# Tap-product expansion moved from fp32 to split fp16 halves: product, split, transpose and selection-matmul pipeline

A Trainium2 kernel in raw Bass, reviewed for correctness before it was run.

## The reference

~~~python
import numpy as np
import jax
import jax.numpy as jnp
def _softmax(x, axis=-1):
    return jax.nn.softmax(x, axis=axis)
def _gelu(x):
    return jax.nn.gelu(x, approximate=True)
def _silu(x):
    return jax.nn.silu(x)
def _sigmoid(x):
    return jax.nn.sigmoid(x)
def _layernorm(x, axis=-1, eps=1e-05):
    m = jnp.mean(x, axis=axis, keepdims=True)
    v = jnp.var(x, axis=axis, keepdims=True)
    return (x - m) / jnp.sqrt(v + eps)
def _scatter_add(tgt, idx, src, axis=0):
    return tgt.at[idx].add(src)
def _segment_sum(src, seg, n):
    return jax.ops.segment_sum(src, seg, n)
kernel_name = 'mk_conv_preact_d2_conv_nchw64_r2_781dd5'
def setup_inputs(seed: int=0):
    np.random.seed(seed)
    _w = jnp.asarray
    def _rec_inputs():
        import jax
        import jax.numpy as jnp
        _gk = jax.random.key(seed)
        x = -0.000125 + 0.9999 * jax.random.normal(jax.random.fold_in(_gk, 1), (8, 32, 128, 128), jnp.float32)
        return x
    x = _rec_inputs()
    def _L0_conv_setup():
        import jax, jax.numpy as jnp
        import numpy as np
        B, C, O, H, W = (8, 32, 32, 128, 128)
        MX, MY = (16, 16)
        key = jax.random.key(seed)
        ks = jax.random.split(key, 7)
        scale = 1.0 / (C * O)
        return {'x': jax.random.normal(ks[0], (B, C, H, W), dtype=jnp.float32), 'w_x_r': scale * jax.random.normal(ks[1], (C, O, MX), dtype=jnp.float32), 'w_x_i': scale * jax.random.normal(ks[2], (C, O, MX), dtype=jnp.float32), 'w_y_r': scale * jax.random.normal(ks[3], (C, O, MY), dtype=jnp.float32), 'w_y_i': scale * jax.random.normal(ks[4], (C, O, MY), dtype=jnp.float32), 'mix_w': jax.random.normal(ks[5], (O, C), dtype=jnp.float32) * (1.0 / np.sqrt(C)), 'mix_b': jax.random.normal(ks[6], (O,), dtype=jnp.float32) * 0.01}
    _L0_conv_all = _L0_conv_setup()
    _L0_conv_in = {k: v for k, v in _L0_conv_all.items() if k in ('w_x_r', 'w_x_i', 'w_y_r', 'w_y_i', 'mix_w', 'mix_b')}
    del _L0_conv_all
    def _L1_conv_setup():
        import jax, jax.numpy as jnp
        from jax import lax
        import numpy as np
        B, C, O, H, W = (4, 32, 32, 64, 64)
        K, S, P, D = (3, 1, 1, 1)
        K2 = K * K
        def _bilinear_sample(img, ys, xs):
            Hc, Wc = (img.shape[-2], img.shape[-1])
            y0 = jnp.floor(ys)
            x0 = jnp.floor(xs)
            y1 = y0 + 1.0
            x1 = x0 + 1.0
            wy1 = ys - y0
            wy0 = 1.0 - wy1
            wx1 = xs - x0
            wx0 = 1.0 - wx1
            def gather(yi, xi):
                valid = ((yi >= 0) & (yi <= Hc - 1) & (xi >= 0) & (xi <= Wc - 1)).astype(img.dtype)
                yc = jnp.clip(yi, 0, Hc - 1).astype(jnp.int32)
                xc = jnp.clip(xi, 0, Wc - 1).astype(jnp.int32)
                return img[:, yc, xc] * valid[None]
            return gather(y0, x0) * (wy0 * wx0)[None] + gather(y0, x1) * (wy0 * wx1)[None] + gather(y1, x0) * (wy1 * wx0)[None] + gather(y1, x1) * (wy1 * wx1)[None]
        key = jax.random.key(seed)
        k1, k2, k3, k4 = jax.random.split(key, 4)
        x = jax.random.normal(k1, (B, C, H, W), jnp.float32)
        w_om = jax.random.normal(k2, (3 * K2, C, K, K), jnp.float32) * 0.01
        b_om = jax.random.normal(k3, (3 * K2,), jnp.float32) * 0.01
        stdv = 1.0 / float(np.sqrt(C * K * K))
        weight = jax.random.uniform(k4, (O, C, K, K), jnp.float32, -stdv, stdv)
        bias = jnp.zeros((O,), jnp.float32)
        return {'x': x, 'w_om': w_om, 'b_om': b_om, 'weight': weight, 'bias': bias}
    _L1_conv_all = _L1_conv_setup()
    _L1_conv_in = {k: v for k, v in _L1_conv_all.items() if k in ('w_om', 'b_om', 'weight', 'bias')}
    del _L1_conv_all
    return {'x': x, 'L0_conv_w_x_r': _L0_conv_in['w_x_r'], 'L0_conv_w_x_i': _L0_conv_in['w_x_i'], 'L0_conv_w_y_r': _L0_conv_in['w_y_r'], 'L0_conv_w_y_i': _L0_conv_in['w_y_i'], 'L0_conv_mix_w': _L0_conv_in['mix_w'], 'L0_conv_mix_b': _L0_conv_in['mix_b'], 'L1_conv_w_om': _L1_conv_in['w_om'], 'L1_conv_b_om': _L1_conv_in['b_om'], 'L1_conv_weight': _L1_conv_in['weight'], 'L1_conv_bias': _L1_conv_in['bias']}
def reference(x, L0_conv_w_x_r, L0_conv_w_x_i, L0_conv_w_y_r, L0_conv_w_y_i, L0_conv_mix_w, L0_conv_mix_b, L1_conv_w_om, L1_conv_b_om, L1_conv_weight, L1_conv_bias):
    import jax
    import jax.numpy as jnp
    def _L0_conv_ref(x, w_x_r, w_x_i, w_y_r, w_y_i, mix_w, mix_b):
        import jax, jax.numpy as jnp
        import numpy as np
        B, C, O, H, W = (8, 32, 32, 128, 128)
        MX, MY = (16, 16)
        Bs, Cs, Hs, Ws = x.shape
        ft_x = jnp.fft.rfft(x, axis=2, norm='ortho')
        mx = min(MX, Hs // 2 + 1)
        w_x = (w_x_r[:, :, :mx] + 1j * w_x_i[:, :, :mx]).astype(ft_x.dtype)
        box = jnp.einsum('bcx,cox->box', ft_x[:, :, :mx, :].mean(-1), w_x)
        out_x = jnp.zeros_like(ft_x).at[:, :, :mx, :].set(box[..., None])
        x_x = jnp.fft.irfft(out_x, n=Hs, axis=2, norm='ortho')
        ft_y = jnp.fft.rfft(x, axis=3, norm='ortho')
        my = min(MY, Ws // 2 + 1)
        w_y = (w_y_r[:, :, :my] + 1j * w_y_i[:, :, :my]).astype(ft_y.dtype)
        boy = jnp.einsum('bcy,coy->boy', ft_y[:, :, :, :my].mean(2), w_y)
        out_y = jnp.zeros_like(ft_y).at[:, :, :, :my].set(boy[:, :, None, :])
        x_y = jnp.fft.irfft(out_y, n=Ws, axis=3, norm='ortho')
        mix = jnp.einsum('bchw,oc->bohw', x, mix_w) + mix_b[None, :, None, None]
        return x_x + x_y + mix
    def _L1_conv_ref(x, w_om, b_om, weight, bias):
        import jax, jax.numpy as jnp
        from jax import lax
        import numpy as np
        B, C, O, H, W = (4, 32, 32, 64, 64)
        K, S, P, D = (3, 1, 1, 1)
        K2 = K * K
        def _bilinear_sample(img, ys, xs):
            Hc, Wc = (img.shape[-2], img.shape[-1])
            y0 = jnp.floor(ys)
            x0 = jnp.floor(xs)
            y1 = y0 + 1.0
            x1 = x0 + 1.0
            wy1 = ys - y0
            wy0 = 1.0 - wy1
            wx1 = xs - x0
            wx0 = 1.0 - wx1
            def gather(yi, xi):
                valid = ((yi >= 0) & (yi <= Hc - 1) & (xi >= 0) & (xi <= Wc - 1)).astype(img.dtype)
                yc = jnp.clip(yi, 0, Hc - 1).astype(jnp.int32)
                xc = jnp.clip(xi, 0, Wc - 1).astype(jnp.int32)
                return img[:, yc, xc] * valid[None]
            return gather(y0, x0) * (wy0 * wx0)[None] + gather(y0, x1) * (wy0 * wx1)[None] + gather(y1, x0) * (wy1 * wx0)[None] + gather(y1, x1) * (wy1 * wx1)[None]
        om = lax.conv_general_dilated(x, w_om, window_strides=(S, S), padding=[(P, P), (P, P)], rhs_dilation=(D, D), dimension_numbers=('NCHW', 'OIHW', 'NCHW')) + b_om[None, :, None, None]
        Ho, Wo = (om.shape[2], om.shape[3])
        off = om[:, :2 * K2].reshape(-1, K2, 2, Ho, Wo)
        mask = jax.nn.sigmoid(om[:, 2 * K2:])
        dy = off[:, :, 0]
        dx = off[:, :, 1]
        ky, kx = jnp.meshgrid(jnp.arange(K), jnp.arange(K), indexing='ij')
        ky = ky.reshape(-1).astype(x.dtype)
        kx = kx.reshape(-1).astype(x.dtype)
        base_y = (jnp.arange(Ho) * S - P).astype(x.dtype)
        base_x = (jnp.arange(Wo) * S - P).astype(x.dtype)
        ys = dy + (ky * D)[None, :, None, None] + base_y[None, None, :, None]
        xs = dx + (kx * D)[None, :, None, None] + base_x[None, None, None, :]
        vals = jax.vmap(_bilinear_sample)(x, ys, xs)
        vals = vals * mask[:, None]
        Oc = weight.shape[0]
        out = jnp.einsum('bckhw,ock->bohw', vals, weight.reshape(Oc, -1, K2))
        return out + bias[None, :, None, None]
    def _gn(v, G=32, eps=1e-05):
        B_, C_, H_, W_ = v.shape
        g = v.reshape(B_, G, C_ // G, H_, W_)
        m = jnp.mean(g, axis=(2, 3, 4), keepdims=True)
        s = jnp.var(g, axis=(2, 3, 4), keepdims=True)
        return ((g - m) / jnp.sqrt(s + eps)).reshape(v.shape)
    def _ln_c(v, eps=1e-06):
        m = jnp.mean(v, axis=1, keepdims=True)
        s = jnp.var(v, axis=1, keepdims=True)
        return (v - m) / jnp.sqrt(s + eps)
    def _ln_t(v, eps=1e-05):
        m = jnp.mean(v, axis=-1, keepdims=True)
        s = jnp.var(v, axis=-1, keepdims=True)
        return (v - m) / jnp.sqrt(s + eps)
    def _to_tokens(v):
        B_, C_, H_, W_ = v.shape
        return v.reshape(B_, C_, H_ * W_).transpose(0, 2, 1)
    def _from_tokens(t, like):
        B_, C_, H_, W_ = like.shape
        return t.transpose(0, 2, 1).reshape(B_, C_, H_, W_)
    x = x + _L0_conv_ref(_gn(x), L0_conv_w_x_r, L0_conv_w_x_i, L0_conv_w_y_r, L0_conv_w_y_i, L0_conv_mix_w, L0_conv_mix_b)
    x = x + _L1_conv_ref(_gn(x), L1_conv_w_om, L1_conv_b_om, L1_conv_weight, L1_conv_bias)
    return x
_drawn_inputs = setup_inputs
def setup_inputs(seed=0):
    import zlib
    import numpy as np
    out = dict(_drawn_inputs(seed))
    spreads = {'L1_conv_bias': (0.0, 0.1)}
    factors = {'L0_conv_w_x_r': 200.0,
     'L0_conv_w_x_i': 200.0,
     'L0_conv_w_y_r': 200.0,
     'L0_conv_w_y_i': 200.0,
     'L0_conv_mix_b': 6.885,
     'L1_conv_b_om': 25.741}
    for name, (base, spread) in spreads.items():
        noise = np.random.default_rng([zlib.crc32(name.encode()), seed]).standard_normal(out[name].shape)
        drawn = base * np.exp(spread * noise) if base else spread * noise
        out[name] = jnp.asarray(drawn.astype(out[name].dtype))
    for name, factor in factors.items():
        out[name] = (out[name] * factor).astype(out[name].dtype)
    return out
~~~

## The kernel before

This version passed the check below.

Parts that the change does not touch are left out, as marked.

~~~python
import concourse.bass as bass
from concourse import mybir
from contextlib import ExitStack
fp32 = mybir.dt.float32
fp16 = mybir.dt.float16
i32 = mybir.dt.int32
u32 = mybir.dt.uint32
ALU = mybir.AluOpType
ACT = mybir.ActivationFunctionType
AX = mybir.AxisListType
C = 32
H = W = 128
IPG = 4
P = IPG * C
HW = H * W
MODES = 16
KS = 3
TAPS = KS * KS
REACH = 2
NSH = 2 * REACH + 1
REG_R, REG_C = 8, 16
TILE_R, TILE_C = 2, 8
TOP, LEFT = 3, 4
PADR = TOP + H + TOP
PADC = LEFT + W + LEFT
NT = W // TILE_C
NPAIR = H // TILE_R
PX = TILE_R * W
OMC = 3 * TAPS
OMG = IPG * C
SQ = NSH * NSH
BLK = 32
QUADS = P // BLK
ROUNDS = KS * TILE_R
RB = IPG * KS
RPX = RB * BLK
RW = QUADS * RPX
SLOT = IPG * NT
YXM = 3 * ROUNDS // TILE_R * RB
VGROUPS = [(0, 1, 2), (3, 4, 5), (6, 7, 8), (9, 10, 11), (12, 13), (14, 15)]
TAPC = TAPS * TILE_R * TILE_C
OM_AT, OMT_AT, CONV_AT = 0, 1, 4
T_AT = (1, 2, 3, 5)
HATS_AT = 2
V_ACT = (1, 1, 1, 0, 1, 1)
UNROLL = 2
NV2 = IPG * KS
BN_EPS = 1e-5
XCH = 512
NXC = HW // XCH
RPC = XCH // W
LOADS = 8
XHR = 8
def v_count(act, gi):
    return sum(1 for a in V_ACT[:gi] if a == act)
VN = [v_count(0, len(VGROUPS)), v_count(1, len(VGROUPS))]
def build(nc, g_count, x, wxr, wxi, wyr, wyi, mixt, mixb, womt, bom, wct, biasc,
          dft, inv, ident_d, perm, sel, cols, gtab, out):
    ctx = ExitStack()
    with ctx:
        def sb(name, shape, dt=fp32):
            return ctx.enter_context(nc.sbuf_tensor(name, shape, dt))
        def pb(name, shape, dt=fp32):
            return ctx.enter_context(nc.psum_tensor(name, shape, dt))
        def sem(name):
            return ctx.enter_context(nc.semaphore(name))
        x1_d = nc.dram_tensor("x1_scratch", (g_count * P, HW), fp32, kind="Internal").ap()
        xh_d = nc.dram_tensor("xh_scratch", (g_count * P, PADR * PADC), fp32, kind="Internal").ap()
        xt_d = nc.dram_tensor("xt_scratch", (g_count * IPG * HW, C), fp32, kind="Internal").ap()
        AW = ROUNDS * RW
        VW = NT * TAPC
        UW = TILE_R * 2 * TAPS * IPG * NSH
        OMW = IPG * TILE_R * PADC
        sizes = [AW, AW, VW, VW, NT * P, NT * P, 2 * RPX, UW, 2 * UW, 2 * OMW]
        big = sb("big", [P, max(2 * HW, sum(sizes))])
        areas = [big[:, sum(sizes[:i]):sum(sizes[:i + 1])] for i in range(len(sizes))]
        X = [big[:, g * HW:(g + 1) * HW] for g in range(g_count)]
        A, VS, XT = areas[0:2], areas[2:4], areas[4:6]
        PT = areas[6].rearrange("p (s n) -> p s n", s=2)
        U = areas[7].rearrange("p (i m k) -> p i m k", i=TILE_R, k=NSH)
        HT = areas[8].rearrange("p (s i m k) -> p s i m k", s=2, i=TILE_R, k=NSH)
        wino = areas[9].rearrange("p (s b r x) -> p s b r x", s=2, b=IPG, r=TILE_R)
        ident = sb("ident", [P, P])
        dft_s = sb("dft_s", [H, 2 * MODES])
        inv_s = sb("inv_s", [2 * MODES, H])
        wsp = sb("wsp", [C, 4, C * MODES])
        mwb = sb("mwb", [P, P])
        mixb_s = sb("mixb_s", [P, 1])
        wom = sb("wom", [KS * C, KS, C])
        bom_s = sb("bom_s", [OMG, 1])
        wc = sb("wc", [KS * C, KS, C])
        v2 = sb("v2", [KS * C, IPG, KS, PX])
        bias_s = sb("bias_s", [P, 1])
        perm_s = sb("perm_s", [P, P])
        sel_s = sb("sel_s", [P, (TILE_R + KS - 1) * (KS + 1), P])
        cols_s = sb("cols_s", [P, 4 + NSH])
        stats = sb("stats", [P, NXC, 6])
        mv = sb("mv", [P, 2, 2])
        col1 = sb("col1", [P, 2, 8])
        sums = sb("sums", [P, 2, 2, H])
        hats = sb("hats", [P, 2, 2, H])
        rt = sb("rt", [H, 2, 2, P])
        fs = sb("fs", [C, 2, 2, MODES, 3, IPG])
        bx = sb("bx", [C, 2, 2, IPG, 2 * MODES])
        bt = sb("bt", [2 * MODES, 2, 2, P])
        xx = sb("xx", [P, 2, 2, H])
        wm = sb("wm", [P, 2, P])
        strips = sb("strips", [P, PADC // TILE_C, REG_R, TILE_C])
        zero = sb("zero", [P, TOP * PADC])
        win = sb("win", [P, 2, REG_R, PADC])
        stg = win
        x1r = sb("x1r", [P, 2, PX])
        outs = sb("outs", [P, 2, PX])
        om_s = sb("om_s", [P, PX])
        msk = sb("msk", [P, TILE_R, TAPS * IPG])
        reach = sb("reach", [P, TILE_R, 2 * TAPS * IPG])
        prod = sb("prod", [P, 2, RB, BLK])
        flag = sb("flag", [1, 2])
        flag_i = sb("flag_i", [1, 1], i32)
        rmax = sb("rmax", [P, 1])
        at = [0]
        def take(rows, n, dt=fp32):
            t = big[0:rows, at[0]:at[0] + n]
            at[0] += n
            return t if dt == fp32 else t.bitcast(dt)
        g_row = take(P, W)
        g_rowT = take(P, P)
        g_tab = take(P, 2 * TAPS + H)
        g_bom = take(P, OMC)
        g_wom = take(C, TAPS * OMC).rearrange("p (k m) -> p k m", k=TAPS)
        g_wc = take(KS * C, KS * C).rearrange("p (j o) -> p j o", j=KS)
        g_win = take(C, KS * PADC).rearrange("p (r x) -> p r x", r=KS)
# ... lines 133 to 150 left out
        g_out = take(C, W)
        pE = pb("pE", [P, QUADS * 512])
        pD = [pE[:, i * 512:(i + 1) * 512] for i in range(2)]
        pH = [pE[:, i * 512:(i + 1) * 512] for i in range(2, 4)]
# ... lines 155 to 186 left out
        win_ld = [sem(f"win_ld{i}") for i in range(2)]
        wino_ld = [sem(f"wino_ld{i}") for i in range(2)]
        v2_ld = sem("v2_ld")
        x1_ld = [sem(f"x1_ld{i}") for i in range(2)]
        out_st = [sem(f"out_st{i}") for i in range(2)]
        om_done = sem("om_done")
        om_act = sem("om_act")
        omT_done = sem("omT_done")
        sub_done = sem("sub_done")
        reach_done = sem("reach_done")
        msk_done = sem("msk_done")
        abs_done = sem("abs_done")
        lin_done = sem("lin_done")
        hats_done = sem("hats_done")
        prod_done = sem("prod_done")
        pt_done = sem("pt_done")
        e_done = sem("e_done")
        e_act = sem("e_act")
        e_dve = sem("e_dve")
        strips_done = sem("strips_done")
        t_done = sem("t_done")
        xt_done = sem("xt_done")
        v_done = sem("v_done")
        v_act = sem("v_act")
        v_dve = sem("v_dve")
        conv_done = sem("conv_done")
        out_ready = sem("out_ready")
        reach_col = sem("reach_col")
        reach_row = sem("reach_row")
        flag_set = sem("flag_set")
        g_const = sem("g_const")
# ... lines 218 to 226 left out
        OWN = 31
        NCONST = 9
        NBLOCK = 4 * IPG + 2 * KS
        N_XH = H // XHR
        PAIRS = g_count * NPAIR
        LOADROWS = H // LOADS
        LOADCH = NXC // LOADS
        def wait(eng, s, v):
            if not (isinstance(v, int) and v <= 0):
                eng.wait_ge(s, v)
# ... lines 237 to 253 left out
        def expanded(q, r, h):
            src = pE[:, h * 1024:(h + 1) * 1024].rearrange("p (a n) -> p a n", a=2)[:, :, 0:RPX]
            return A[q][:, r * RW + h * (RW // 2):r * RW + (h + 1) * (RW // 2)] \
                .rearrange("p (a n j) -> p a n j", a=2, j=2), src.rearrange("p a (j n) -> p a n j", j=2)
        def rounds(on, N, q, r, ahead):
            if r + ahead < ROUNDS:
                return (N - 1, 1 - q, r + ahead) if on[1] else None
# ... lines 261 to 263 left out
        def _(sp):
# ... lines 265 to 271 left out
            for dst, src in ((dft_s[:, :], dft), (inv_s[:, :], inv),
# ... lines 273 to 277 left out
                             (perm_s[:, :], perm), (sel_s[:, :, :], sel)):
                sp.dma_start(dst, src).then_inc(const_ld, 16)
            for g in range(1, g_count):
                load_images(g)
# ... lines 282 to 311 left out
            def load_window(n, q, place):
                g, local = place(n)
                wait(sp, strips_done, n - 1)
                src = local * (TILE_R * PADC)
                sp.dma_start(win[:, q, :, :].rearrange("p a b -> p (a b)"),
                             xh_d[g * P:(g + 1) * P, bass.ds(src, REG_R * PADC)]).then_inc(win_ld[q], 16)
                wait(sp, om_done, n - 1)
                for ky in range(KS):
                    rows = xh_d[g * P:(g + 1) * P, bass.ds(src + (TOP - 1 + ky) * PADC, TILE_R * PADC)]
                    sp.dma_start(wino[ky * C:(ky + 1) * C, q, :, :, :].rearrange("c b r x -> c b (r x)"),
                                 rows.rearrange("(b c) n -> c b n", b=IPG)).then_inc(wino_ld[q], 16)
            def step(N, q, on, place):
# ... lines 324 to 332 left out
                if on[1]:
                    g, local = place(N - 1)
                    wait(sp, out_ready, N - 2)
                    sp.dma_start(x1r[:, 1 - q, :], x1_d[g * P:(g + 1) * P, bass.ds(local * PX, PX)]) \
                        .then_inc(x1_ld[1 - q], 16)
                if on[2]:
                    sp.wait_ge(v_act, (N - 1) * VN[1])
                    sp.wait_ge(v_dve, (N - 1) * VN[0])
                    wait(sp, conv_done, N - 2)
                    for b in range(IPG):
                        for ky in range(KS):
# ... lines 344 to 351 left out
            with sp.If(far > 0):
# ... lines 353 to 356 left out
                for g in range(g_count):
                    xt_v = xt_d[g * IPG * HW:(g + 1) * IPG * HW, :].rearrange("(i y x) c -> x y i c", i=IPG, y=H)
                    with sp.Fori(0, H) as r:
                        sp.dma_start(g_row, xh_d[g * P:(g + 1) * P, bass.ds(r * PADC + (TOP * PADC + LEFT), W)]) \
                            .then_inc(g_row_ld, 16)
                        sp.wait_ge(g_row_copied, r + (g * H + 1))
                        sp.nop(nofuse=True)
                        sp.dma_start(xt_v[:, bass.ds(r, 1), :, :].rearrange("x y i c -> x (y i) c"),
                                     g_rowT.rearrange("p (i c) -> p i c", i=IPG)).then_inc(g_row_st, 16)
                        sp.wait_ge(g_row_st, (r + (g * H + 1)) * 16)
                        sp.nop(nofuse=True)
                sp.sem_inc(g_ready, 1)
                for i in range(images):
                    m = g_sem[i // IPG]
                    at0 = (i % IPG) * H
                    with sp.Fori(0, H) as y:
                        sp.dma_start(g_win.rearrange("p r x -> p (r x)"),
                                     xh_d[i * C:(i + 1) * C, bass.ds(y * PADC + (TOP - 1) * PADC, KS * PADC)]) \
                            .then_inc(m["load"], 16)
                        sp.dma_start(g_x1, x1_d[i * C:(i + 1) * C, bass.ds(y * W, W)]).then_inc(m["load"], 16)
                        sp.wait_ge(m["out"], y + (at0 + 1))
                        sp.nop(nofuse=True)
                        sp.dma_start(out[i * C:(i + 1) * C, bass.ds(y * W, W)], g_out).then_inc(m["store"], 16)
                        sp.wait_ge(m["store"], (y + (at0 + 1)) * 16)
                        sp.nop(nofuse=True)
        @block.gpsimd
        def _(pool):
            for t in (mwb[:, :], wom[:, :, :], bom_s[:, :], zero[:, :], stg[:, :, :, :],
                      reach[:, :, :], prod[:, :, :, :]):
                last = nc.gpsimd.memset(t, 0.0)
            last.then_inc(zeroed, 1)
            def step(N, q, on, place):
                for r in range(ROUNDS):
                    ahead = rounds(on, N, q, r, 2)
                    if ahead:
                        n, qn, rn = ahead
                        i, ky = rn % TILE_R, rn // TILE_R
                        if rn == 0:
                            pool.wait_ge(hats_done, n + 1)
                        wait(pool, pt_done, n * ROUNDS + rn - 1)
                        pool.nop(nofuse=True)
                        o = ky * RB
                        hy = HT[:, qn, i, o:o + RB, :].rearrange("p m (s o) -> p m s o", o=1)
                        hx = HT[:, qn, i, TAPS * IPG + o:TAPS * IPG + o + RB, :] \
                            .rearrange("p m (o s) -> p m o s", o=1)
                        nc.gpsimd.tensor_tensor(
                            prod[:, rn % 2, :, 0:SQ].rearrange("p m (a b) -> p m a b", a=NSH),
                            hy.to_broadcast([P, RB, NSH, NSH]), hx.to_broadcast([P, RB, NSH, NSH]),
                            ALU.mult).then_inc(prod_done, 1)
                    if on[1] and r == 0:
                        n = N - 1
                        pool.wait_ge(win_ld[1 - q], (n - (1 - q)) * 8 + 16)
                        wait(pool, t_done, n * 4)
                        pool.nop(nofuse=True)
                        nc.gpsimd.tensor_copy(strips[:, :, :, :].rearrange("p s r x -> p r s x"),
                                              win[:, 1 - q, :, :].rearrange("p r (s x) -> p r s x", x=TILE_C))                             .then_inc(strips_done, 1)
                    if on[0] and r == HATS_AT:
                        pool.wait_ge(lin_done, N + 1)
                        pool.wait_ge(msk_done, N + 1)
                        pool.nop(nofuse=True)
                        hy = HT[:, q, :, 0:TAPS * IPG, :]
                        m = msk[:, :, :].rearrange("p i (m o) -> p i m o", o=1)
                        nc.gpsimd.tensor_tensor(hy, hy, m.to_broadcast([P, TILE_R, TAPS * IPG, NSH]),
                                                ALU.mult).then_inc(hats_done, 1)
            steps(pool, step)
            pool.wait_ge(flag_set, 1)
            far = pool.value_load(flag_i[0:1, 0:1], min_val=0, max_val=1)
            with pool.If(far > 0):
                pool.wait_ge(g_ready, 1)
                for i in range(images):
                    m = g_sem[i // IPG]
                    at0 = (i % IPG) * H
                    with pool.Fori(0, H) as y:
                        pool.wait_ge(m["idx"], y + (at0 + 1))
                        pool.nop(nofuse=True)
                        for k in range(4 * TAPS):
                            nc.gpsimd.indirect_dma_start(
                                out=g_val[:, k * C:(k + 1) * C], out_offset=None, in_=xt_d,
                                in_offset=bass.IndirectOffsetOnAxis(ap=g_idx[:, k:k + 1], axis=0)) \
                                .then_inc(g_gather[i][k // TAPS], 16)
                        pool.wait_ge(m["valT"], y + (at0 + 1))
                        pool.nop(nofuse=True)
        @block.scalar
        def _(act):
# ... lines 441 to 455 left out
                deviation(g, 1)
                act.wait_ge(norm1, g + 1)
                first = 0
                if g == 0:
                    for q in range(2):
                        normalize(g, 0, q)
                    first = 1
                with act.Fori(first, N_XH // 2) as j:
                    for q in range(2):
                        act.wait_ge(xh_st[q], (j + g * (N_XH // 2)) * 16)
                        normalize(g, j, q)
            act.wait_ge(x1_st, 16 * LOADS * g_count)
            act.wait_ge(blocks_ld, 16 * NBLOCK)
            def step(N, q, on, place):
                for r in range(ROUNDS):
                    if on[1]:
                        act.wait_ge(e_done, (N - 1) * ROUNDS + (r + 1))
                        if r == 0:
                            wait(act, v_done, (N - 2) * len(VGROUPS))
                        nc.scalar.activation(*expanded(1 - q, r, 0), ACT.Copy).then_inc(e_act, 1)
                    if on[0] and r == OM_AT:
                        act.wait_ge(om_done, N + 1)
                        wait(act, omT_done, N)
                        nc.scalar.activation(
                            om_s[:, :].rearrange("p (i j t) -> p i j t", i=TILE_R, t=NT),
                            pM[:, 0:PX].rearrange("p (i t j) -> p i j t", i=TILE_R, t=NT),
                            ACT.Identity, bias=bom_s[:, 0:1]).then_inc(om_act, 1)
                    if on[0] and r == OMT_AT + 1:
                        u = U.rearrange("p i m k -> p (i m k)")
                        act.wait_ge(sub_done, N + 1)
                        nc.scalar.activation(u, u, ACT.Abs).then_inc(abs_done, 1)
                        act.wait_ge(abs_done, N + 1)
                        wait(act, prod_done, (N - 1) * ROUNDS)
                        nc.scalar.activation(HT[:, q, :, :, :].rearrange("p i m k -> p (i m k)"), u, ACT.Relu,
                                             bias=cols_s[:, 1:2], scale=-1.0).then_inc(lin_done, 1)
                    if on[2] and V_ACT[r]:
                        act.wait_ge(v_done, (N - 2) * len(VGROUPS) + (r + 1))
                        if v_count(1, r) == 0:
                            wait(act, v2_ld, (N - 3) * (16 * NV2))
                        nc.scalar.activation(*evacuate(q, r), ACT.Copy).then_inc(v_act, 1)
                    if on[0] and r == OMT_AT:
                        act.wait_ge(omT_done, N + 1)
                        wait(act, hats_done, N)
                        nc.scalar.activation(
                            msk[:, :, :],
                            pM[:, 0:PX].rearrange("p (i m) -> p i m", i=TILE_R)[:, :, 2 * TAPS * IPG:3 * TAPS * IPG],
                            ACT.Sigmoid).then_inc(msk_done, 1)
                    if on[1] and r in T_AT:
                        k = T_AT.index(r)
                        act.wait_ge(t_done, (N - 1) * 4 + (k + 1))
                        if k == 0:
                            wait(act, v_done, (N - 3) * len(VGROUPS) + len(VGROUPS))
                        nc.scalar.activation(XT[1 - q][:, k * 512:(k + 1) * 512], pR[:, :],
                                             ACT.Copy).then_inc(xt_done, 1)
            steps(act, step)
            act.wait_ge(flag_set, 1)
# ... lines 512 to 520 left out
        def _(dve):
# ... lines 522 to 526 left out
            for g in range(g_count):
                for i in range(LOADS):
                    dve.wait_ge(x_ld[g][i], 16)
                    with dve.Fori(i * LOADCH, (i + 1) * LOADCH) as k:
# ... lines 531 to 533 left out
                        nc.vector.bn_stats(stats[:, bass.ds(k, 1), :].rearrange("p a b -> p (a b)"),
                                           part).then_inc(stats_done, 1)
                dve.wait_ge(stats_done, (g + 1) * NXC)
                nc.vector.bn_aggr(mv[:, g, :], stats[:, :, :].rearrange("p a b -> p (a b)")).then_inc(aggr, 1)
# ... lines 538 to 597 left out
                        last.then_inc(x1_rows, 1)
                        dve.wait_ge(x1_rows, k + (g * NXC + 1))
                        nc.vector.bn_stats(stats[:, bass.ds(k, 1), :].rearrange("p a b -> p (a b)"),
                                           X[g][:, bass.ds(j * (2 * XCH) + q * XCH, XCH)]).then_inc(x1_done, 1)
                dve.wait_ge(x1_done, (g + 1) * NXC)
                dve.wait_ge(sd_done, g_count)
                nc.vector.bn_aggr(mv[:, g, :], stats[:, :, :].rearrange("p a b -> p (a b)")).then_inc(aggr, 1)
                dve.wait_ge(aggr, g_count + g + 1)
                dve.wait_ge(sd_done, g_count + g + 1)
                link(nc.vector.reciprocal(col1[:, g, 6:7], col1[:, g, 5:6]))
                nc.vector.scalar_tensor_tensor(out=col1[:, g, 7:8], in0=mv[:, g, 0:1], scalar=-1.0,
                                               in1=col1[:, g, 6:7], op0=ALU.mult, op1=ALU.mult).then_inc(norm1, 1)
            dve.wait_ge(x1_st, 16 * LOADS * g_count)
            dve.wait_ge(xh_done, N_XH * g_count)
            def turn(n, rn):
                dve.wait_ge(prod_done, n * ROUNDS + (rn + 1))
                wait(dve, e_done, n * ROUNDS + (rn - 1))
                nc.vector.transpose(PT[:, rn % 2, :], prod[:, rn % 2, :, :].rearrange("p m k -> p (m k)")) \
                    .then_inc(pt_done, 1)
            def step(N, q, on, place):
                for r in range(ROUNDS):
                    ahead = rounds(on, N, q, r, 1)
                    if ahead:
                        n, qn, rn = ahead
                        turn(n, rn)
                    if on[1]:
                        dve.wait_ge(e_done, (N - 1) * ROUNDS + (r + 1))
                        if r == 0:
                            wait(dve, v_done, (N - 2) * len(VGROUPS))
                        nc.vector.tensor_copy(*expanded(1 - q, r, 1)).then_inc(e_dve, 1)
                    if on[0] and r == OMT_AT:
                        dve.wait_ge(msk_done, N + 1)
                        wait(dve, lin_done, N)
                        wait(dve, reach_done, N)
                        off = pM[:, 0:PX].rearrange("p (i m) -> p i m", i=TILE_R)[:, :, 0:2 * TAPS * IPG]
                        shape = [P, TILE_R, 2 * TAPS * IPG, NSH]
                        grid = cols_s[:, 4:4 + NSH].rearrange("p (a b k) -> p a b k", a=1, b=1)
                        nc.vector.tensor_tensor(U,
                                                off.rearrange("p i (m o) -> p i m o", o=1).to_broadcast(shape),
                                                grid.to_broadcast(shape), ALU.subtract).then_inc(sub_done, 1)
                    if on[0] and r == HATS_AT:
                        dve.wait_ge(abs_done, N + 1)
                        nc.vector.tensor_tensor(reach[:, :, :], U[:, :, :, REACH], reach[:, :, :],
                                                ALU.max).then_inc(reach_done, 1)
                    if on[2] and not V_ACT[r]:
                        dve.wait_ge(v_done, (N - 2) * len(VGROUPS) + (r + 1))
                        if v_count(0, r) == 0:
                            wait(dve, v2_ld, (N - 3) * (16 * NV2))
                        nc.vector.tensor_copy(*evacuate(q, r)).then_inc(v_dve, 1)
                    if on[3] and r == CONV_AT:
# ... lines 648 to 735 left out
        def _(pe):
            mm = nc.tensor.matmul
            pe.wait_ge(ident_ld, 16)
            for g in range(g_count):
                def add_rows(k, start, stop):
                    return mm(pD[g][:, :], ident[:, :], X[g][:, bass.ds(k * XCH, XCH)], start=start, stop=stop)
                for i in range(LOADS):
# ... lines 743 to 749 left out
                    with pe.Fori(lo, hi) as k:
                        add_rows(k, False, False)
                add_rows(NXC - 1, False, True).then_inc(colsum_done, 1)
            pe.wait_ge(const_ld, 16 * NCONST)
            for g in range(g_count):
# ... lines 755 to 766 left out
            for g in range(g_count):
                pe.wait_ge(fs_done, g + 1)
                for d in range(2):
                    for f in range(MODES):
                        o = ((g * 2 + d) * MODES + f) * 2 * IPG
                        dst = pV[0][0:C, o:o + 2 * IPG]
                        for part in range(2):
                            w = wsp[:, 2 * d + part, :].rearrange("c (o f) -> c o f", f=MODES)[:, :, f]
                            src = fs[:, g, d, f, 1 - part:3 - part, :].rearrange("c a b -> c (a b)")
                            last = mm(dst, w, src, start=(part == 0), stop=(part == 1))
            last.then_inc(box_done, 1)
            pe.wait_ge(bx_done, 1)
# ... lines 779 to 786 left out
            for g in range(g_count):
                for d in range(2):
                    o = (g * 2 + d) * H
                    mm(pM[:, o:o + H], bt[:, g, d, :], inv_s[:, :], start=True, stop=True)
                last = mm(pR[:, g:g + 1], mwb[:, :], col1[:, g, 2:3], start=True, stop=True)
            last.then_inc(inv_done, 1)
            def mix(g, j, q):
                mm(pD[q][:, :], wm[:, g, :], X[g][:, bass.ds(j * (2 * XCH) + q * XCH, XCH)],
                   start=True, stop=True).then_inc(mix_done, 1)
            for g in range(g_count):
                first = 0
                if g == 0:
                    for q in range(2):
                        mix(g, 0, q)
                    first = 1
                with pe.Fori(first, NXC // 2) as j:
                    for q in range(2):
                        pe.wait_ge(x1_rows, j * 2 + (g * NXC + q - 1))
                        mix(g, j, q)
            pe.wait_ge(blocks_ld, 16 * NBLOCK)
            def expand(n, rn):
                pe.wait_ge(pt_done, n * ROUNDS + (rn + 1))
                wait(pe, e_act, n * ROUNDS + rn)
                wait(pe, e_dve, n * ROUNDS + rn)
                i, ky = rn % TILE_R, rn // TILE_R
                for ox in range(KS + 1):
                    slots = [(kx, ox - kx) for kx in range(KS - 1, -1, -1) if 0 <= ox - kx < 2]
                    for u in range(QUADS):
                        part = slice(u * BLK, (u + 1) * BLK)
                        src = PT[part, rn % 2, :].rearrange("p (b m) -> p b m", b=IPG)
                        dst = pE[:, u * 512:u * 512 + RPX]
                        at = [(KS - 1 - kx) * BLK + j * NT for kx, j in slots]
                        to = [j * KS * SLOT + kx * SLOT for kx, j in slots]
                        if len(slots) == 1:
                            rhs = src[:, :, at[0]:at[0] + NT]
                            o = dst[:, to[0]:to[0] + SLOT]
                        else:
                            e = to[1] - to[0]
                            rhs = PT[part, rn % 2, :].rearrange("p (b h m) -> p h b m", b=IPG, h=2)
                            rhs = rhs[:, :, :, at[0]:at[0] + NT]
                            o = dst[:, to[0]:to[0] + 2 * e].rearrange("p (h n) -> p h n", h=2)[:, :, 0:SLOT]
                        last = mm(o, sel_s[part, (i + ky) * (KS + 1) + ox, :], rhs, start=True, stop=True)
                last.then_inc(e_done, 1)
            def step(N, q, on, place):
                for r in range(ROUNDS):
                    if on[1]:
                        expand(N - 1, r)
                    if on[2]:
                        n = N - 2
                        tiles = VGROUPS[r]
                        if r == 0:
                            pe.wait_ge(e_act, n * ROUNDS + ROUNDS)
                            pe.wait_ge(e_dve, n * ROUNDS + ROUNDS)
                            pe.wait_ge(xt_done, n * 4 + 4)
                        before = r - 2 if r >= 2 else len(VGROUPS) - 2 + r
                        a = V_ACT[before]
                        wait(pe, (v_dve, v_act)[a], (n if r >= 2 else n - 1) * VN[a] + v_count(a, before) + 1)
                        av = A[q].rearrange("p (m n j) -> p n m j", n=SLOT, j=2)
                        for t in tiles:
                            o = (t - tiles[0]) * TAPC
                            for b in range(IPG):
                                last = mm(pV[r % 2][b * C:(b + 1) * C, o:o + TAPC],
                                          XT[q][:, t * P + b * C:t * P + (b + 1) * C],
                                          av[:, b * NT + t, :, :], start=True, stop=True)
                        last.then_inc(v_done, 1)
                    if on[0] and r == OM_AT:
                        wait(pe, sub_done, N)
                        wait(pe, msk_done, N)
                        wait(pe, out_ready, N - 3)
                        pe.wait_ge(wino_ld[q], (N - q) * (8 * KS) + 16 * KS)
                        for kx in range(KS):
                            x0 = LEFT - 1 + kx
                            for b in range(IPG):
                                last = mm(pM[b * C:(b + 1) * C, 0:PX], wom[:, kx, :],
                                          wino[0:KS * C, q, b, :, x0:x0 + W],
                                          start=(kx == 0), stop=(kx == KS - 1))
                        last.then_inc(om_done, 1)
                    if on[3] and r == CONV_AT:
                        n = N - 3
                        pe.wait_ge(v2_ld, (n + 1) * (16 * NV2))
                        wait(pe, out_ready, n)
                        if on[0]:
                            pe.wait_ge(sub_done, N + 1)
# ... lines 870 to 884 left out
                    if on[1] and r in T_AT:
                        n = N - 1
                        t4 = T_AT.index(r)
                        wait(pe, xt_done, n * 4 + t4)
                        if t4 == 0:
                            pe.wait_ge(strips_done, n + 1)
# ... lines 891 to 902 left out
            with pe.If(far > 0):
# ... lines 904 to 908 left out
                for i in range(images):
                    m = g_sem[i // IPG]
                    at0 = (i % IPG) * H
                    with pe.Fori(0, H) as y:
                        pe.wait_ge(m["load"], (y + (at0 + 1)) * 32)
                        for t in range(TAPS):
                            ky, kx = divmod(t, KS)
                            x0 = LEFT - 1 + kx
                            last = mm(pR[:, 0:OMC], g_win[:, ky, x0:x0 + W], g_wom[:, t, :],
                                      start=(t == 0), stop=(t == TAPS - 1))
                        last.then_inc(m["om"], 1)
# ... lines 920 to 925 left out
                        for j in range(KS):
                            last = mm(pV[0][0:C, 0:W], g_wc[:, j, :], g_vT[:, j * W:(j + 1) * W],
                                      start=(j == 0), stop=(j == KS - 1))
                        last.then_inc(m["conv"], 1)
def constants():
    import numpy as np
    a = {}
    h = np.arange(H)
    f = np.arange(MODES)
    ang = 2 * np.pi * ((h[:, None] * f[None, :]) % H) / H
    a["dft"] = np.concatenate([np.cos(ang), -np.sin(ang)], 1).astype(np.float32)
    wgt = np.where(f == 0, 1.0, 2.0)[:, None] / H
    a["inv"] = np.concatenate([wgt * np.cos(ang.T), -wgt * np.sin(ang.T)], 0).astype(np.float32)
    a["inv"][MODES] = 0.0
    a["ident"] = np.eye(P, dtype=np.float32)
    cols = np.zeros((P, 4 + NSH), np.float32)
    cols[:, 1] = 1.0
    cols[:, 2] = 3e38
    cols[:, 3] = BN_EPS
    cols[:, 4:] = np.arange(NSH) - REACH
    a["cols"] = cols
    perm = np.zeros((P, P), np.float32)
    for f in range(3):
        for k in range(TAPS):
            ky, kx = divmod(k, KS)
            for b in range(IPG):
                perm[b * C + f * TAPS + k, f * TAPS * IPG + ky * RB + b * KS + KS - 1 - kx] = 1
    a["perm"] = perm
    sel = np.zeros((QUADS, BLK, TILE_R + KS - 1, KS + 1, REG_C // TILE_C, REG_R, TILE_C), np.float32)
    for u in range(QUADS):
        for sy in range(NSH):
            for sx in range(NSH):
                for oy in range(TILE_R + KS - 1):
                    for ox in range(KS + 1):
                        half, col = divmod(2 * u + ox + sx + LEFT - 1 - REACH, TILE_C)
                        sel[u, sy * NSH + sx, oy, ox, half, oy + sy + TOP - 1 - REACH, col] = 1
    a["sel"] = sel.reshape(P, (TILE_R + KS - 1) * (KS + 1), P)
    k = np.arange(TAPS)
    a["gtab"] = np.concatenate([np.broadcast_to(k // KS - 1.0, (P, TAPS)),
                                (k % KS - 1.0)[None, :] + np.arange(W)[:, None],
                                np.broadcast_to(np.arange(H) * 1.0, (P, H))], 1).astype(np.float32)
    return a
def kernel(x, L0_conv_w_x_r, L0_conv_w_x_i, L0_conv_w_y_r, L0_conv_w_y_i, L0_conv_mix_w, L0_conv_mix_b,
           L1_conv_w_om, L1_conv_b_om, L1_conv_weight, L1_conv_bias):
    import numpy as np
    import concourse.bacc as bacc
    from concourse.bass_utils import run_bass_kernel_spmd
    order = list(range(0, 2 * TAPS, 2)) + list(range(1, 2 * TAPS, 2)) + list(range(2 * TAPS, 3 * TAPS))
    arrays = {
        "x": x, "wxr": L0_conv_w_x_r, "wxi": L0_conv_w_x_i, "wyr": L0_conv_w_y_r, "wyi": L0_conv_w_y_i,
        "mixt": np.asarray(L0_conv_mix_w).T, "mixb": np.asarray(L0_conv_mix_b).reshape(C, 1),
        "womt": np.asarray(L1_conv_w_om)[order].reshape(OMC, C, TAPS).transpose(2, 1, 0),
        "bom": np.asarray(L1_conv_b_om)[order].reshape(OMC, 1),
        "wct": np.asarray(L1_conv_weight).reshape(C, C, TAPS).transpose(2, 1, 0),
        "biasc": np.asarray(L1_conv_bias).reshape(C, 1),
    }
    arrays.update({k: v for k, v in constants().items()})
    arrays = {k: np.ascontiguousarray(v) for k, v in arrays.items()}
    n = arrays["x"].shape[0]
    nc = bacc.Bacc("TRN2", target_bir_lowering=False, num_devices=1)
    names = ["x", "wxr", "wxi", "wyr", "wyi", "mixt", "mixb", "womt", "bom", "wct", "biasc",
             "dft", "inv", "ident", "perm", "sel", "cols", "gtab"]
    args = [nc.dram_tensor("in_" + k, arrays[k].shape, mybir.dt.from_np(arrays[k].dtype),
                           kind="ExternalInput").ap() for k in names]
    out = nc.dram_tensor("out", (n * C, HW), fp32, kind="ExternalOutput").ap()
# ... lines 991 to 994 left out
~~~

## The change

The fp32 selection matmuls that expand the bilinear tap products become fp16 matmuls without losing fp32-level accuracy. Each product is split into a rounded fp16 high part, written by ScalarE, and an fp16 remainder, written by GpSimd. The two parts sit in one 32-bit word, so VectorE still transposes a single fp32 tile. TensorE then adds the two halves in PSUM against a one-hot fp16 matrix, and the product stage runs one round earlier to make room for the split.

~~~diff
--- before.py
+++ after.py
@@ -1,4 +1,5 @@
+import itertools
 import concourse.bass as bass
 from concourse import mybir
 from contextlib import ExitStack
 fp32 = mybir.dt.float32
@@ -76,8 +77,9 @@
         areas = [big[:, sum(sizes[:i]):sum(sizes[:i + 1])] for i in range(len(sizes))]
         X = [big[:, g * HW:(g + 1) * HW] for g in range(g_count)]
         A, VS, XT = areas[0:2], areas[2:4], areas[4:6]
         PT = areas[6].rearrange("p (s n) -> p s n", s=2)
+        PH = areas[6].bitcast(fp16).rearrange("p (s n h) -> p s n h", s=2, h=2)
         U = areas[7].rearrange("p (i m k) -> p i m k", i=TILE_R, k=NSH)
         HT = areas[8].rearrange("p (s i m k) -> p s i m k", s=2, i=TILE_R, k=NSH)
         wino = areas[9].rearrange("p (s b r x) -> p s b r x", s=2, b=IPG, r=TILE_R)
         ident = sb("ident", [P, P])
@@ -91,9 +93,9 @@
         wc = sb("wc", [KS * C, KS, C])
         v2 = sb("v2", [KS * C, IPG, KS, PX])
         bias_s = sb("bias_s", [P, 1])
         perm_s = sb("perm_s", [P, P])
-        sel_s = sb("sel_s", [P, (TILE_R + KS - 1) * (KS + 1), P])
+        sel_s = sb("sel_s", [P, (TILE_R + KS - 1) * (KS + 1), P], fp16)
         cols_s = sb("cols_s", [P, 4 + NSH])
         stats = sb("stats", [P, NXC, 6])
         mv = sb("mv", [P, 2, 2])
         col1 = sb("col1", [P, 2, 8])
@@ -113,9 +115,12 @@
         outs = sb("outs", [P, 2, PX])
         om_s = sb("om_s", [P, PX])
         msk = sb("msk", [P, TILE_R, TAPS * IPG])
         reach = sb("reach", [P, TILE_R, 2 * TAPS * IPG])
-        prod = sb("prod", [P, 2, RB, BLK])
+        prod = sb("prod", [P, 2, RB, SQ])
+        halves = sb("halves", [P, 2, RPX])
+        half = halves[:, :, :].rearrange("p s n -> p (s n)").bitcast(fp16) \
+            .rearrange("p (s m k h) -> p s m k h", s=2, m=RB, h=2)
         flag = sb("flag", [1, 2])
         flag_i = sb("flag_i", [1, 1], i32)
         rmax = sb("rmax", [P, 1])
         at = [0]
@@ -198,8 +203,10 @@
         abs_done = sem("abs_done")
         lin_done = sem("lin_done")
         hats_done = sem("hats_done")
         prod_done = sem("prod_done")
+        high_done = sem("high_done")
+        low_done = sem("low_done")
         pt_done = sem("pt_done")
         e_done = sem("e_done")
         e_act = sem("e_act")
         e_dve = sem("e_dve")
@@ -381,29 +388,36 @@
                         sp.nop(nofuse=True)
         @block.gpsimd
         def _(pool):
             for t in (mwb[:, :], wom[:, :, :], bom_s[:, :], zero[:, :], stg[:, :, :, :],
-                      reach[:, :, :], prod[:, :, :, :]):
+                      reach[:, :, :], halves[:, :, :]):
                 last = nc.gpsimd.memset(t, 0.0)
             last.then_inc(zeroed, 1)
             def step(N, q, on, place):
                 for r in range(ROUNDS):
-                    ahead = rounds(on, N, q, r, 2)
+                    ahead = rounds(on, N, q, r, 3)
                     if ahead:
                         n, qn, rn = ahead
                         i, ky = rn % TILE_R, rn // TILE_R
                         if rn == 0:
                             pool.wait_ge(hats_done, n + 1)
-                        wait(pool, pt_done, n * ROUNDS + rn - 1)
+                        wait(pool, high_done, n * ROUNDS + rn - 1)
                         pool.nop(nofuse=True)
                         o = ky * RB
                         hy = HT[:, qn, i, o:o + RB, :].rearrange("p m (s o) -> p m s o", o=1)
                         hx = HT[:, qn, i, TAPS * IPG + o:TAPS * IPG + o + RB, :] \
                             .rearrange("p m (o s) -> p m o s", o=1)
                         nc.gpsimd.tensor_tensor(
-                            prod[:, rn % 2, :, 0:SQ].rearrange("p m (a b) -> p m a b", a=NSH),
+                            prod[:, rn % 2, :, :].rearrange("p m (a b) -> p m a b", a=NSH),
                             hy.to_broadcast([P, RB, NSH, NSH]), hx.to_broadcast([P, RB, NSH, NSH]),
                             ALU.mult).then_inc(prod_done, 1)
+                    ahead = rounds(on, N, q, r, 2)
+                    if ahead:
+                        n, qn, rn = ahead
+                        pool.wait_ge(high_done, n * ROUNDS + rn + 1)
+                        pool.nop(nofuse=True)
+                        nc.gpsimd.tensor_tensor(half[:, rn % 2, :, 0:SQ, 1], prod[:, rn % 2, :, :],
+                                                half[:, rn % 2, :, 0:SQ, 0], ALU.subtract).then_inc(low_done, 1)
                     if on[1] and r == 0:
                         n = N - 1
                         pool.wait_ge(win_ld[1 - q], (n - (1 - q)) * 8 + 16)
                         wait(pool, t_done, n * 4)
@@ -467,8 +481,15 @@
             act.wait_ge(x1_st, 16 * LOADS * g_count)
             act.wait_ge(blocks_ld, 16 * NBLOCK)
             def step(N, q, on, place):
                 for r in range(ROUNDS):
+                    ahead = rounds(on, N, q, r, 2)
+                    if ahead:
+                        n, qn, rn = ahead
+                        act.wait_ge(prod_done, n * ROUNDS + rn + 1)
+                        wait(act, pt_done, n * ROUNDS + rn - 1)
+                        nc.scalar.activation(half[:, rn % 2, :, 0:SQ, 0], prod[:, rn % 2, :, :],
+                                             ACT.Copy).then_inc(high_done, 1)
                     if on[1]:
                         act.wait_ge(e_done, (N - 1) * ROUNDS + (r + 1))
                         if r == 0:
                             wait(act, v_done, (N - 2) * len(VGROUPS))
@@ -609,11 +630,11 @@
                                                in1=col1[:, g, 6:7], op0=ALU.mult, op1=ALU.mult).then_inc(norm1, 1)
             dve.wait_ge(x1_st, 16 * LOADS * g_count)
             dve.wait_ge(xh_done, N_XH * g_count)
             def turn(n, rn):
-                dve.wait_ge(prod_done, n * ROUNDS + (rn + 1))
+                dve.wait_ge(low_done, n * ROUNDS + (rn + 1))
                 wait(dve, e_done, n * ROUNDS + (rn - 1))
-                nc.vector.transpose(PT[:, rn % 2, :], prod[:, rn % 2, :, :].rearrange("p m k -> p (m k)")) \
+                nc.vector.transpose(PT[:, rn % 2, :], halves[:, rn % 2, :]) \
                     .then_inc(pt_done, 1)
             def step(N, q, on, place):
                 for r in range(ROUNDS):
                     ahead = rounds(on, N, q, r, 1)
@@ -810,23 +831,23 @@
                 wait(pe, e_dve, n * ROUNDS + rn)
                 i, ky = rn % TILE_R, rn // TILE_R
                 for ox in range(KS + 1):
                     slots = [(kx, ox - kx) for kx in range(KS - 1, -1, -1) if 0 <= ox - kx < 2]
-                    for u in range(QUADS):
+                    for h, u in itertools.product(range(2), range(QUADS)):
                         part = slice(u * BLK, (u + 1) * BLK)
-                        src = PT[part, rn % 2, :].rearrange("p (b m) -> p b m", b=IPG)
+                        src = PH[part, rn % 2, :, h].rearrange("p (b m) -> p b m", b=IPG)
                         dst = pE[:, u * 512:u * 512 + RPX]
                         at = [(KS - 1 - kx) * BLK + j * NT for kx, j in slots]
                         to = [j * KS * SLOT + kx * SLOT for kx, j in slots]
                         if len(slots) == 1:
                             rhs = src[:, :, at[0]:at[0] + NT]
                             o = dst[:, to[0]:to[0] + SLOT]
                         else:
                             e = to[1] - to[0]
-                            rhs = PT[part, rn % 2, :].rearrange("p (b h m) -> p h b m", b=IPG, h=2)
+                            rhs = PH[part, rn % 2, :, h].rearrange("p (b a m) -> p a b m", b=IPG, a=2)
                             rhs = rhs[:, :, :, at[0]:at[0] + NT]
                             o = dst[:, to[0]:to[0] + 2 * e].rearrange("p (h n) -> p h n", h=2)[:, :, 0:SLOT]
-                        last = mm(o, sel_s[part, (i + ky) * (KS + 1) + ox, :], rhs, start=True, stop=True)
+                        last = mm(o, sel_s[part, (i + ky) * (KS + 1) + ox, :], rhs, start=(h == 0), stop=(h == 1))
                 last.then_inc(e_done, 1)
             def step(N, q, on, place):
                 for r in range(ROUNDS):
                     if on[1]:
@@ -950,9 +971,9 @@
             ky, kx = divmod(k, KS)
             for b in range(IPG):
                 perm[b * C + f * TAPS + k, f * TAPS * IPG + ky * RB + b * KS + KS - 1 - kx] = 1
     a["perm"] = perm
-    sel = np.zeros((QUADS, BLK, TILE_R + KS - 1, KS + 1, REG_C // TILE_C, REG_R, TILE_C), np.float32)
+    sel = np.zeros((QUADS, BLK, TILE_R + KS - 1, KS + 1, REG_C // TILE_C, REG_R, TILE_C), np.float16)
     for u in range(QUADS):
         for sy in range(NSH):
             for sx in range(NSH):
                 for oy in range(TILE_R + KS - 1):
~~~

## The check

The check is the build for the chip, then a run in the instruction-level simulator with its race detector on. The run must end, and the outputs must be finite and agree with the reference within bounds. The ways it can end:

A. it passes
B. a data race: two accesses to the same memory (SBUF, PSUM or DRAM) that nothing orders, a PSUM bank conflict among them
C. a semaphore race: a wait that different increments can meet, or an increment or clear that is not ordered with a wait and can change what the wait sees
D. deadlock or hang: instructions wait on each other for ever, whether the build finds the cycle, the simulator stops, or the run times out
E. NaN or inf turns up in an output or on the way
F. wrong values: finite, but they differ from the reference by more than the check allows
G. a read of memory that was never written or still holds another tile's data, or an access out of bounds
H. the build refuses the kernel: no space, an operand or instruction that the hardware rules do not allow, or a check of the builder such as low-precision accumulation
I. the chip stops the program with an error

## The review, before the run

Let k = n*ROUNDS + rn. The stages are P(k) product on Pool, H(k) high half on ACT, L(k) low half on Pool, T(k) transpose on DVE and X(k) expand on PE.

**Ordering on `halves`.** H(k) overwrites slot k%2 after `wait(act, pt_done, n * ROUNDS + rn - 1)`, so T(k-2) has read it. L(k) waits for `high_done` k+1 and inherits that order. T(k) waits for `low_done` k+1, which implies H(k). H(k+2) waits for T(k), which followed L(k), so L's read of the high half is closed too. The startup memset precedes P(0) on Pool and reaches ACT through `prod_done`. Safe.

**Ordering on `prod`.** H(k) waits for `prod_done` k+1. L(k) reads what Pool wrote, and the path P(k), H(k), L(k) through `prod_done` and `high_done` orders it. P(k+2) overwrites the slot after `wait(pool, high_done, n * ROUNDS + rn - 1)`, which covers ACT's read.

The other reader of that slot is L(k) on Pool itself, and no wait on `low_done` stands between L(k) and P(k+2). Only Pool program order protects this write after read, except at `rn` = 0, where the wait on `hats_done` covers L(k) too. Each Pool core serves the same 16 partitions in both instructions and takes them in order (GPSIMD Engine Reference), so the bytes are safe on the chip. A detector that asked for a semaphore here would object. This is the place that deserves the least trust.

**Deadlock.** In global round G the order is Pool P(G+3), L(G+2); ACT H(G+2), evacuation(G); DVE T(G+1), evacuation(G); PE X(G).
- P(G+3) needs H(G+1), from the previous round.
- H(G+2) needs P(G+2) and T(G), both from the previous round.
- L(G+2) needs H(G+2), which does not wait on this round's Pool work.
- T(G+1) needs L(G+1) and X(G-1). X(G) needs T(G) and evacuation(G-1).

No cycle appears. With lead 3, the first product of item N falls at r=3, and Pool issues the hats at `HATS_AT` = 2, one round earlier. ACT's `lin` at r=2 waits only for the products of items up to N-2. In the first step P starts at r=3, H and L at r=4, T at r=5, so counts start in step. `high_done` and `low_done` each have one incrementing engine.

**PSUM.** For each `ox`, the loop runs h=0 over four banks with start, then h=1 over the same four with stop. A start clears written-bits over the whole bank, not data (PSUM — Partial Sum Buffer). The bank's earlier group has stopped by then, and each `ox` uses its own columns. No two row tiles share a bank. The guards `e_act` and `e_dve` are unchanged.

**Shapes.** `halves` is 2×384 fp32, or 1536 fp16, which equals 2·12·32·2. `PH` gives 384 words per slot with two halves. For `ox` = 1 the starts are 32 and 80, and for `ox` = 2 they are 0 and 48. Both pairs are 48 apart, matching `a=2`, m=48. The extra element stride is 4 bytes and the odd half starts 2-byte aligned.

**Space.** `sel_s` shrinks from 8192 to 4096 bytes per partition. `prod` plus `halves` take 5472 instead of 3072. The net is a saving.

**Uninitialised reads.** `prod` is now 25 wide and fully written. Columns 25–31 of each `halves` block stay zero from the memset.

**dtypes.** `sel` is fp16 in DRAM and SBUF, so its load does not cast. Both matmul operands are fp16. The Pool subtract mixes fp32 and fp16 inputs, which should be accepted. The size-changing `bitcast` acts on a flat contiguous axis.

**Numerics.** Products lie in [0, 1]. The remainder is exact in fp32 before rounding to fp16, leaving an error near 2^-24. The packed word has the small remainder in its upper bits, so it cannot look like NaN. It often looks subnormal: any remainder below 2^-17 gives a zero fp32 exponent. A transpose that flushed subnormals would lose the high part, but a same-dtype transpose should move the bits unchanged.

Chances: A 0.75, B 0.10, C 0.01, D 0.03, E 0.01, F 0.04, G 0.01, H 0.04, I 0.01.

Forecast: A

## The result

The version failed with a data race.

~~~text
RaceCondition: Single-core race (core 0)
WRITE(prod) without proper synchronization with prior op READ(prod) which is Pool instruction #16, but this WRITE is only synchronized with Pool instructions through #14.
Prior Instruction I-1088 :  PL TensorTensor out=[dt.float16@halves_set+1:[[1536, 128], [64, 12], [2, 25]]] in=[dt.float32@prod_set:[[600, 128], [1, 300]], dt.float16@halves_set:[[1536, 128], [64, 12], [2, 25]]] op=AluOpType.subtract  update:S[low_done]++1
Current Instruction I-1091 :  PL TensorTensor out=[dt.float32@prod_set:[[600, 128], [1, 300]]] in=[dt.float32@big_set+28684:[[32768, 128], [1, 60], [0, 5]], dt.float32@big_set+28864:[[32768, 128], [5, 12], [0, 5], [1, 5]]] op=AluOpType.mult  update:S[prod_done]++1
~~~

## The repair

A later version passed the same check. Against the failing version:

~~~diff
--- before.py
+++ after.py
@@ -395,18 +395,19 @@
             def step(N, q, on, place):
                 for r in range(ROUNDS):
                     ahead = rounds(on, N, q, r, 3)
                     if ahead:
                         n, qn, rn = ahead
                         i, ky = rn % TILE_R, rn // TILE_R
                         if rn == 0:
                             pool.wait_ge(hats_done, n + 1)
                         wait(pool, high_done, n * ROUNDS + rn - 1)
+                        wait(pool, low_done, n * ROUNDS + rn - 1)
                         pool.nop(nofuse=True)
                         o = ky * RB
                         hy = HT[:, qn, i, o:o + RB, :].rearrange("p m (s o) -> p m s o", o=1)
                         hx = HT[:, qn, i, TAPS * IPG + o:TAPS * IPG + o + RB, :] \
                             .rearrange("p m (o s) -> p m o s", o=1)
                         nc.gpsimd.tensor_tensor(
                             prod[:, rn % 2, :, :].rearrange("p m (a b) -> p m a b", a=NSH),
                             hy.to_broadcast([P, RB, NSH, NSH]), hx.to_broadcast([P, RB, NSH, NSH]),
                             ALU.mult).then_inc(prod_done, 1)
~~~

## Why

**The fault.** The change gave `prod` a second reader, on Pool itself, without making the next writer wait for it. The new low-half instruction reads the slot: `nc.gpsimd.tensor_tensor(half[:, rn % 2, :, 0:SQ, 1], prod[:, rn % 2, :, :],` and so on, counted by `low_done`. The product two rounds later overwrites that slot after only `wait(pool, high_done, n * ROUNDS + rn - 1)`. That wait covers ScalarE's read of the slot, not Pool's own.

**Which instructions.** The areas before `HT` take 2·9216 + 2·2304 + 2·2048 + 768 + 720 = 28624 words. The current instruction reads `big_set+28684`, which is `HT` + 60, and `big_set+28864`, which is `HT` + 240. With 5 words per `m`, these are m = 12 and m = 36 + 12, at `s` = 0 and `i` = 0. So `ky` = 1 and `rn` = 2: this is the product of round 2, into slot 0. The prior instruction reads `prod` at offset 0 and writes `halves_set+1`, the low half of slot 0.

With leads of 3 and 2, one step issues, for the item it starts:
- r=3: product 0.
- r=4: product 1, then low half 0.
- r=5: product 2, then low half 1.

So low half 0 is the data instruction just before product 2. The two numbers between I-1088 and I-1091 leave room for the wait and the `nop`. The wrap of `rounds` into the next item is in left-out lines, but these numbers agree with it.

**Why no path covers it.** Product 2 waits for `high_done` ≥ n*ROUNDS + 1, which high half 0 meets. High half 0 had waited for product 0. So Pool knows that product 0 finished, but nothing says so of product 1 or low half 0. Low half 0 is #16. If only data instructions are numbered and this is the first item, product 1 is #15 and product 0 is #14, which fits "only synchronized with Pool instructions through #14". The tool does not state how it numbers.

The longer path does not reach far enough either. High half k waits for transpose k-2, which waited for low half k-2. That orders product k+2 after low half k-2, not after low half k. Before the change the only reader of `prod` was the VectorE transpose, and the `pt_done` wait covered it.

**The repair.** The added line is `wait(pool, low_done, n * ROUNDS + rn - 1)`. Only the low-half instruction increments `low_done`, once per round, so for product k the value k-1 means that low halves through k-2 are complete. The last of these is the Pool reader of the slot about to be written. For the first two rounds of the first item the value is at most 0 and the helper skips the wait. The low half waited for stands in an earlier round of Pool's code, so Pool does not block itself.

This supplies a real completion edge and does not hide the pair from the detector. The older `high_done` line is now implied: low half k-2 itself waited for high half k-2. Dropping it should also pass (not run). The fp16 split, the PSUM flags, the layouts and the leads are all unchanged by the repair. Its pass shows that none of them needed a change for this check.

**Not settled.** The message does not say which item the pair belongs to, only that `HT` slot 0 was in use. No run shows whether `prod` would ever hold wrong bytes without the wait.

## On a chip

Probably only the checker objects. By the Trainium skill's GPSIMD Engine Reference, each Q7 core owns the same 16 partitions in every instruction and starts the next one only after finishing its own share, so a core should not overwrite `prod` bytes it has yet to read. That page warns of reads of partitions written by another core, which is not this case, and no chip run of the pair is shown.

## The review in hindsight

The review found the exact pair. It wrote that "no wait on `low_done` stands between L(k) and P(k+2)" and that "A detector that asked for a semaphore here would object." It called this the place deserving least trust, then gave B 0.10 and forecast A.

The sentence "Only Pool program order protects this write after read" is right for the reported pair. The step that went wrong is weighing it by an argument about the chip. The check runs a race detector, and whether that credits program order on one engine was left unchecked.

The code had evidence. Pool waits on its own increment before reading `HT`: `pool.wait_ge(hats_done, n + 1)`. ScalarE waits on its own `abs_done` between two of its activations, and VectorE waits on its own `stats_done` before `bn_aggr`. Those are reads after writes. VectorE also runs `wait(dve, reach_done, N)` before its subtract overwrites `U`, which its own earlier `reach` instruction read: a guarded write after read on one engine. So the passing kernel did not lean on program order at these places. An unguarded reuse on Pool should therefore have been given far more than 0.10.

The slot algebra, the deadlock trace, the PSUM group order and the space count agree with the repaired version passing.

## What to carry to other kernels

When a change adds a reader to a reused buffer, list every reader again and give the next writer a wait that covers each one, including a reader on the writer's own engine. Here the race detector did not accept Pool program order for a write after a read. Follow a transitive path to its exact index: here the chain through the transpose reached low half k-2, while product k+2 needed low half k. Waits that an engine already makes on its own semaphore are a sign that program order alone may not be enough, for the check or on the chip.
